# A change to a kernel

A Trainium2 kernel in Tile for eight cores. Each change is traced through the code before it is run; then its result is given, and at the end why.

## The inputs

From the reference program:

~~~python
kernel_name = 'mk_decoder_preln_d1_seqx_r8_d85b9a'
~~~

The reference program's inputs, by name, type and shape, before any split over the cores:

~~~text
x: bfloat16 [16, 56, 128]
ctx_1024: bfloat16 [16, 1500, 128]
fside_BxS2_0: bfloat16 [16, 1500]
L0_attn_qkv_w: bfloat16 [384, 128]
L0_attn_qkv_b: bfloat16 [384]
L0_attn_proj_w: bfloat16 [128, 128]
L0_attn_proj_b: bfloat16 [128]
L0_xattn_Wq: bfloat16 [128, 128]
L0_xattn_Wk: bfloat16 [128, 128]
L0_xattn_Wv: bfloat16 [128, 128]
L0_xattn_Wo: bfloat16 [128, 128]
L0_ffn_Wg: bfloat16 [128, 32]
L0_ffn_W1: bfloat16 [32, 128, 64]
L0_ffn_W2: bfloat16 [32, 64, 128]
L0_ffn_W3: bfloat16 [32, 128, 64]
L0_ffn_Ws1: bfloat16 [128, 128]
L0_ffn_Ws2: bfloat16 [128, 128]
L0_ffn_Ws3: bfloat16 [128, 128]
~~~

## The kernel

This version passes the check below. Lines that stand in the diff are not repeated here, as marked.

~~~python
import math
from concourse import mybir
import concourse.bass as bass
F32 = mybir.dt.float32
BF = mybir.dt.bfloat16
I32 = mybir.dt.int32
ACT = mybir.ActivationFunctionType
ALU = mybir.AluOpType
AX = mybir.AxisListType
NB, S, D, H, HD = 2, 56, 128, 16, 8
SK, KC, NCH = 1500, 125, 12
NE, HE, NP = 32, 64, 17
T = NB * S
SCALE = 1.0 / math.sqrt(HD)
EPS = 1e-5
def input_shard_spec():
    ax = ("core_a", "core_b", "hbm")
    return {
        "x": (ax, None, None),
        "ctx_1024": (ax, None, None),
        "fside_BxS2_0": (ax, None),
    }
def kernel(tc, ins, outs):
    nc = tc.nc
    out = outs[0]
    with (
        tc.sbuf_pool(name="const", bufs=1) as cp,
        tc.sbuf_pool(name="work", bufs=1) as wp,
# ... lines 29 to 108 stand in the diff
        nc.vector.bn_aggr(mv[:], st[:])
        rs1 = wp.tile([T, 1], F32, name="rs1")
        nc.scalar.activation(rs1[:], mv[:, 1:2], ACT.Ln, bias=epsT[0:T])
# ... lines 112 to 121 stand in the diff
        wT = cp.tile([128, 3, D], BF, name="wT")
        wtP = ps_sc()
# ... lines 124 to 149 stand in the diff
            for r in range(2):
                nc.tensor.matmul(sP[64 * b:64 * b + 64, r, 0:448], lhsT=kT[64 * r:64 * r + 64, 64 * b:64 * b + 64],
# ... lines 152 to 221 stand in the diff
            vP = ps_ms()
            nc.tensor.matmul(vP[:, 0:n], lhsT=onesD[:], rhs=sq[:], start=True, stop=True)
            rs = wp.tile([128, n], F32, name="rs" + tag)
            nc.scalar.activation(rs[:], vP[:, 0:n], ACT.Ln, bias=epsT[:])
            nc.scalar.activation(rs[:], rs[:], ACT.Exp, scale=-0.5)
            return rs
# ... lines 228 to 326 stand in the diff
~~~

## The check

Each version is built for the chip and then run in the instruction-level simulator with its race detector on. The run must end, and the outputs must be finite and agree with the reference within bounds. A version can fail by a data race, a semaphore race, a deadlock, NaN or inf, wrong values, a read of memory that it has not written, or a refusal by the build. The simulator fills memory that was never written with NaN and refuses most reads of bytes that still belong to an earlier tile. Tile gives a tile its slot at its first write; tiles of one tag take their slots in the order in which the code first writes them, while other ready work may be reordered; a deadlock over slots is found when the kernel is built. The race detector takes semaphore waits and drains, with what follows from them, as order. Queue order serves between TensorE's matmuls and transposes, except in the row-tile case below; on another engine it does not order a compute instruction's write after an earlier compute instruction's read, whatever the distance. It also counts as data races, when nothing orders them, two engines on one PSUM bank and 32-partition quadrant, reads included; two matmuls from different row tiles of one tiling mode into one bank and quadrant; and two Pool instructions in which different Q7 cores both read or both write the same 16 partitions, the cores being counted from each operand's start partition. A wait on an engine's compute instruction covers its earlier compute instructions. Most reads of SBUF or PSUM bytes last written under another tensor's name are refused, padding included.

## Change 1, to the kernel above

~~~diff
--- before.py
+++ after.py
@@ -29,80 +29,52 @@
         tc.sbuf_pool(name="rot", bufs=4) as rp,
         tc.psum_pool(name="ps", bufs=2) as pp,
     ):
-        def ps_sc():
-            return pp.tile([128, 2, 512], F32, name="sc", tag="sc")
+        def ps_sc(dt=F32):
+            return pp.tile([128, 2, 512 if dt == F32 else 1024], dt, name="sc", tag="sc")
         def ps_ms():
             return pp.tile([128, 512], F32, name="ms", tag="ms")
         def ps_acc():
             return pp.tile([128, 512], F32, name="acc", tag="acc")
+        nc.scalar.preload_act_table_set("natural_log_exp_and_others")
         xN = cp.tile([T, D], BF, name="xN")
         nc.sync.dma_start(out=xN[:], in_=ins["x"][:, :, :].rearrange("b s d -> (b s) d"))
         qkvN = cp.tile([128, 3, D], BF, name="qkvN")
         nc.scalar.dma_start(out=qkvN[:], in_=ins["L0_attn_qkv_w"][:, :].rearrange("(c e) d -> e c d", c=3))
+        ctxN = cp.tile([KC, NB, NCH, D], BF, name="ctxN")
+        nc.sync.dma_start(out=ctxN[:, 0], in_=ins["ctx_1024"][0].rearrange("(p c) d -> p c d", c=NCH))
         qb = cp.tile([128, 1], BF, name="qb")
         bvr = cp.tile([1, D], BF, name="bvr")
         pbr = cp.tile([1, D], BF, name="pbr")
         qkvb = ins["L0_attn_qkv_b"]
+        wN = cp.tile([128, 5, D], BF, name="wN")
+        nc.sync.dma_start(out=wN[:, 1], in_=ins["L0_xattn_Wk"][:, :])
+        nc.sync.dma_start(out=wN[:, 2], in_=ins["L0_xattn_Wv"][:, :])
+        nc.sync.dma_start(out=wN[:, 0], in_=ins["L0_attn_proj_w"][:, :])
+        nc.sync.dma_start(out=wN[:, 3], in_=ins["L0_xattn_Wq"][:, :])
+        idI = cp.tile([128, 128], I32, name="idI")
+        nc.gpsimd.iota(idI[:], pattern=[[1, 128]], base=0, channel_multiplier=-1)
+        hI = cp.tile([128, 16], I32, name="hI")
+        nc.gpsimd.iota(hI[:], pattern=[[-8, 16]], base=0, channel_multiplier=1)
+        epsT = cp.tile([128, 1], F32, name="epsT")
+        nc.vector.memset(epsT[:], EPS)
+        vld = cp.tile([1, 128], BF, name="vld")
+        nc.vector.memset(vld[:], 1.0)
+        nc.vector.memset(vld[:, 56:64], 0.0)
+        nc.vector.memset(vld[:, 120:128], 0.0)
+        ones1 = cp.tile([1, T], BF, name="ones1")
+        nc.vector.memset(ones1[:], 1.0)
+        onesD = cp.tile([128, 128], BF, name="onesD")
+        nc.vector.memset(onesD[:], 1.0 / D)
+        xnT = wp.tile([128, NB, 64], BF, name="xnT")
+        nc.vector.memset(xnT[:], 0.0)
+        IC = cp.tile([128, 256], BF, name="IC")
+        ident = IC[:, 0:128]
+        nc.vector.tensor_scalar(ident, idI[:], 0.0, None, ALU.is_equal)
+        biasN = cp.tile([KC, NB, NCH], BF, name="biasN")
+        nc.gpsimd.dma_start(out=biasN[:], in_=ins["fside_BxS2_0"][:, :].rearrange("b (p c) -> p b c", c=NCH))
         nc.gpsimd.dma_start(out=qb[:], in_=qkvb[0:128].rearrange("(p o) -> p o", o=1))
         nc.gpsimd.dma_start(out=bvr[:], in_=qkvb[256:384].rearrange("(o p) -> o p", o=1))
         nc.gpsimd.dma_start(out=pbr[:], in_=ins["L0_attn_proj_b"][:].rearrange("(o p) -> o p", o=1))
-        ctxN = cp.tile([KC, NB, NCH, D], BF, name="ctxN")
-        nc.sync.dma_start(out=ctxN[:, 0], in_=ins["ctx_1024"][0].rearrange("(p c) d -> p c d", c=NCH))
-        wN = cp.tile([128, 5, D], BF, name="wN")
-        for i, (n, q) in enumerate((
-            ("L0_attn_proj_w", nc.scalar), ("L0_xattn_Wk", nc.sync), ("L0_xattn_Wv", nc.sync),
-            ("L0_xattn_Wq", nc.scalar), ("L0_xattn_Wo", nc.sync))):
-            q.dma_start(out=wN[:, i], in_=ins[n][:, :])
-        nc.sync.dma_start(out=ctxN[:, 1], in_=ins["ctx_1024"][1].rearrange("(p c) d -> p c d", c=NCH))
-        biasN = cp.tile([KC, NB, NCH], BF, name="biasN")
-        nc.gpsimd.dma_start(out=biasN[:], in_=ins["fside_BxS2_0"][:, :].rearrange("b (p c) -> p b c", c=NCH))
-        wgN = cp.tile([128, NE], BF, name="wgN")
-        nc.sync.dma_start(out=wgN[:], in_=ins["L0_ffn_Wg"][:, :])
-        w1 = cp.tile([128, NP * 128], BF, name="w1")
-        w3 = cp.tile([128, NP * 128], BF, name="w3")
-        w2 = cp.tile([128, NP, D], BF, name="w2")
-        for wt, n, ns in ((w1, "L0_ffn_W1", "L0_ffn_Ws1"), (w3, "L0_ffn_W3", "L0_ffn_Ws3")):
-            nc.sync.dma_start(out=wt[:, 0:128], in_=ins[ns][:, :])
-            nc.sync.dma_start(out=wt[:, 128:].rearrange("d (e h) -> d e h", h=HE),
-                              in_=ins[n][:, :, :].rearrange("e d h -> d e h"))
-        nc.sync.dma_start(out=w2[:, 0], in_=ins["L0_ffn_Ws2"][:, :])
-        nc.sync.dma_start(out=w2[:, 1:], in_=ins["L0_ffn_W2"][:, :, :].rearrange("(p a) h d -> (a h) p d", a=2))
-        idI = cp.tile([128, 128], I32, name="idI")
-        nc.gpsimd.iota(idI[:], pattern=[[1, 128]], base=0, channel_multiplier=-1)
-        IC = cp.tile([128, 256], BF, name="IC")
-        ident = IC[:, 0:128]
-        nc.vector.tensor_scalar(ident, idI[:], 0.0, None, ALU.is_equal)
-        nc.vector.tensor_scalar(IC[:, 128:256], ident, 1.0 / D, None, ALU.subtract)
-        hI = cp.tile([128, 16], I32, name="hI")
-        nc.gpsimd.iota(hI[:], pattern=[[-8, 16]], base=0, channel_multiplier=1)
-        m16 = cp.tile([128, 16], F32, name="m16")
-        nc.vector.tensor_scalar(m16[:], hI[:], 0.0, None, ALU.is_ge)
-        nc.vector.scalar_tensor_tensor(m16[:], hI[:], 7.0, m16[:], ALU.is_le, ALU.mult)
-        m8 = cp.tile([128, 8], F32, name="m8")
-        nc.vector.tensor_tensor(m8[:], m16[:, 0:8], m16[:, 8:16], ALU.add)
-        m4 = cp.tile([128, 4], F32, name="m4")
-        nc.vector.tensor_tensor(m4[:], m8[:, 0:4], m8[:, 4:8], ALU.add)
-        m8x = cp.tile([128, 8, T], BF, name="m8x")
-        nc.gpsimd.tensor_copy(m8x[:], m8[:].unsqueeze(2).to_broadcast([128, 8, T]))
-        onesD = cp.tile([128, 128], BF, name="onesD")
-        nc.gpsimd.memset(onesD[:], 1.0 / D)
-        vld = cp.tile([1, 128], BF, name="vld")
-        nc.gpsimd.memset(vld[:], 1.0)
-        nc.gpsimd.memset(vld[:, 56:64], 0.0)
-        nc.gpsimd.memset(vld[:, 120:128], 0.0)
-        ones1 = cp.tile([1, T], BF, name="ones1")
-        nc.gpsimd.memset(ones1[:], 1.0)
-        epsT = cp.tile([128, 1], F32, name="epsT")
-        nc.gpsimd.memset(epsT[:], EPS)
-        dmP = ps_ms()
-        nc.tensor.matmul(dmP[:, 0:32], lhsT=vld[:], rhs=ones1[:, 0:32], start=True, stop=True)
-        denM = cp.tile([128, 32], BF, name="denM")
-        nc.vector.tensor_copy(denM[:], dmP[:, 0:32])
-        pbc = cp.tile([1, D], BF, name="pbc")
-        pbs = cp.tile([1, 1], F32, name="pbs")
-        nc.vector.reduce_sum(pbs[:], pbr[:], axis=AX.X)
-        nc.vector.tensor_scalar(pbs[:], pbs[:], 1.0 / D, None, ALU.mult)
-        nc.vector.tensor_scalar(pbc[:], pbr[:], pbs[:, 0:1], None, ALU.subtract)
         st = wp.tile([T, 6], F32, name="st")
         mv = wp.tile([T, 2], F32, name="mv")
         nc.vector.bn_stats(st[:], xN[:])
@@ -112,10 +84,6 @@
         nc.scalar.activation(rs1[:], rs1[:], ACT.Exp, scale=-0.5)
         xn = wp.tile([T, D], BF, name="xn")
         nc.vector.tensor_scalar(xn[:], xN[:], mv[:, 0:1], rs1[:, 0:1], ALU.subtract, ALU.mult)
-        xcN = wp.tile([T, D], BF, name="xcN")
-        nc.vector.tensor_scalar(xcN[:], xN[:], mv[:, 0:1], None, ALU.subtract)
-        xnT = wp.tile([128, NB, 64], BF, name="xnT")
-        nc.gpsimd.memset(xnT[:], 0.0)
         xnP = ps_ms()
         nc.tensor.matmul(xnP[:, 0:T], lhsT=xn[:], rhs=ident[0:T, 0:T], start=True, stop=True)
         nc.vector.tensor_copy(xnT[:, :, 0:S], xnP[:, 0:T].rearrange("p (b s) -> p b s", b=NB))
@@ -124,26 +92,40 @@
         for i in range(3):
             nc.tensor.matmul(wtP[:, 0, i * 128:(i + 1) * 128], lhsT=qkvN[:, i], rhs=ident, start=True, stop=True)
         nc.scalar.copy(wT[:].rearrange("p c d -> p (c d)"), wtP[:, 0, 0:384])
+        m16 = cp.tile([128, 16], F32, name="m16")
+        nc.vector.tensor_scalar(m16[:], hI[:], 0.0, None, ALU.is_ge)
+        nc.vector.scalar_tensor_tensor(m16[:], hI[:], 7.0, m16[:], ALU.is_le, ALU.mult)
+        m8 = cp.tile([128, 8], F32, name="m8")
+        nc.vector.tensor_tensor(m8[:], m16[:, 0:8], m16[:, 8:16], ALU.add)
+        m4 = cp.tile([128, 4], F32, name="m4")
+        nc.vector.tensor_tensor(m4[:], m8[:, 0:4], m8[:, 4:8], ALU.add)
+        m8x = cp.tile([128, 8, S], BF, name="m8x")
+        nc.gpsimd.tensor_copy(m8x[:], m8[:].unsqueeze(2).to_broadcast([128, 8, S]))
+        dmP = ps_acc()
+        nc.tensor.matmul(dmP[:, 0:32], lhsT=vld[:], rhs=ones1[:, 0:32], start=True, stop=True)
+        denM = cp.tile([128, 32], BF, name="denM")
+        nc.vector.tensor_copy(denM[:], dmP[:, 0:32])
+        nc.vector.tensor_scalar(IC[:, 128:256], ident, 1.0 / D, None, ALU.subtract)
         qP = ps_sc()
         xf = xnT[:].rearrange("p b s -> p (b s)")
         nc.tensor.matmul(qP[:, 0, 0:128], lhsT=wT[:, 0], rhs=xf, start=True, stop=True)
-        nc.tensor.matmul(qP[:, 0, 128:256], lhsT=wT[:, 1], rhs=xf, start=True, stop=True)
-        nc.tensor.matmul(qP[:, 0, 256:384], lhsT=xf, rhs=wT[:, 2], start=True, stop=False)
-        nc.tensor.matmul(qP[:, 0, 256:384], lhsT=vld[:], rhs=bvr[:], start=False, stop=True)
+        nc.tensor.matmul(qP[:, 1, 0:128], lhsT=wT[:, 1], rhs=xf, start=True, stop=True)
+        nc.tensor.matmul(qP[:, 1, 256:384], lhsT=xf, rhs=wT[:, 2], start=True, stop=False)
+        nc.tensor.matmul(qP[:, 1, 256:384], lhsT=vld[:], rhs=bvr[:], start=False, stop=True)
         qT = wp.tile([128, T], BF, name="qT")
         kT = wp.tile([128, 128], BF, name="kT")
         vS = wp.tile([128, D], BF, name="vS")
         nc.vector.tensor_scalar(qT[:].rearrange("p (b s) -> p b s", b=NB),
                                 qP[:, 0, 0:128].rearrange("p (b s) -> p b s", b=NB)[:, :, 0:S],
                                 qb[:, 0:1], None, ALU.add)
-        nc.scalar.copy(kT[:], qP[:, 0, 128:256])
-        nc.scalar.copy(vS[:], qP[:, 0, 256:384])
+        nc.scalar.copy(kT[:], qP[:, 1, 0:128])
+        nc.scalar.copy(vS[:], qP[:, 1, 256:384])
         qbd1 = wp.tile([128, NB, 8, S], BF, name="qbd1")
         def blockdiag(dst, src):
             for b in range(NB):
                 nc.vector.tensor_tensor(
                     dst[:, b], src[:, b * S:(b + 1) * S].unsqueeze(1).to_broadcast([128, 8, S]),
-                    m8x[:, :, 0:S], ALU.mult)
+                    m8x[:], ALU.mult)
         blockdiag(qbd1, qT)
         sP = ps_sc()
         for b in range(NB):
@@ -152,70 +134,51 @@
                                  rhs=qbd1[64 * r:64 * r + 64, b].rearrange("p h s -> p (h s)"), start=True, stop=True)
         p1 = wp.tile([128, 896], BF, name="p1")
         nc.scalar.activation(p1[:].rearrange("p (r n) -> p r n", r=2), sP[:, :, 0:448], ACT.Exp, scale=SCALE)
-        def pv(acc, lhs, den, p, rows, first, last):
+        def pv_half(o, lhs, p, rows, start, stop):
             for g in range(4):
                 pr = slice(32 * g, 32 * g + 32)
-                rhs = p[rows, 224 * g:224 * g + 224]
-                nc.tensor.matmul(acc[pr, 0:224], lhsT=lhs[rows, pr], rhs=rhs, start=first, stop=last, skip_group_check=True,
-                                 tile_position=(rows.start, 32 * g))
-            for g in range(4):
-                pr = slice(32 * g, 32 * g + 32)
-                rhs = p[rows, 224 * g:224 * g + 224]
-                nc.tensor.matmul(acc[pr, 224:448], lhsT=den[rows, 0:32], rhs=rhs, start=False, stop=last, skip_group_check=True,
-                                 tile_position=(rows.start, 32 * g))
+                l = lhs[rows, pr] if lhs.shape[-1] == 128 else lhs[rows, 0:32]
+                nc.tensor.matmul(o[pr, :], lhsT=l, rhs=p[rows, 224 * g:224 * g + 224],
+                                 start=start, stop=stop, skip_group_check=True, tile_position=(rows.start, 32 * g))
+        aD, aU = ps_sc(), ps_sc()
+        for b in range(NB):
+            pv_half(aD[:, b, 0:224], denM, p1, slice(64 * b, 64 * b + 64), True, True)
+        for b in range(NB):
+            pv_half(aU[:, b, 0:224], vS, p1, slice(64 * b, 64 * b + 64), True, True)
         un1 = wp.tile([128, 4, NB, S], BF, name="un1")
-        for b in range(NB):
-            acc = ps_acc()
-            pv(acc, vS, denM, p1, slice(64 * b, 64 * b + 64), True, True)
-            r = rp.tile([128, 4, S], F32, name="rec")
-            nc.vector.reciprocal(r[:], acc[:, 224:448].rearrange("p (h s) -> p h s", h=4))
-            nc.vector.tensor_tensor(un1[:, :, b], acc[:, 0:224].rearrange("p (h s) -> p h s", h=4), r[:], ALU.mult)
+        ri = wp.tile([128, NB, 224], F32, name="ri")
+        nc.scalar.activation(ri[:], aD[:, :, 0:224], ACT.Ln)
+        nc.scalar.activation(ri[:], ri[:], ACT.Exp, scale=-1.0)
+        for b in range(NB):
+            nc.vector.tensor_tensor(un1[:, :, b], aU[:, b, 0:224].rearrange("p (h s) -> p h s", h=4),
+                                    ri[:, b].rearrange("p (h s) -> p h s", h=4), ALU.mult)
         PM = cp.tile([128, 4, 256], BF, name="PM")
         OM = cp.tile([128, 4, 256], BF, name="OM")
-        for wi, dst in ((0, PM), (4, OM)):
-            tP = ps_ms()
+        def masked_w(dst, wi):
+            tP = ps_acc()
             nc.tensor.matmul(tP[:, 0:256], lhsT=wN[:, wi], rhs=IC[:], start=True, stop=True)
+            tS = wp.tile([128, 256], BF, name="tS%d" % wi)
+            nc.vector.tensor_copy(tS[:], tP[:, 0:256])
             for h in range(4):
-                nc.scalar.mul(dst[:, h], tP[:, 0:256], m4[:, h:h + 1])
-        wT2 = cp.tile([128, 3, D], BF, name="wT2")
-        tP = ps_ms()
-        for i in range(3):
-            nc.tensor.matmul(tP[:, i * 128:(i + 1) * 128], lhsT=wN[:, 1 + i], rhs=ident, start=True, stop=True)
-        nc.scalar.copy(wT2[:].rearrange("p c d -> p (c d)"), tP[:, 0:384])
-        ctxT = cp.tile([128, NB, NCH * KC], BF, name="ctxT")
-        KT = cp.tile([128, NB, NCH * KC], BF, name="KT")
-        V = cp.tile([KC, NB, NCH, D], BF, name="V")
-        eb = cp.tile([KC, NB, NCH], F32, name="eb")
-        nc.scalar.activation(eb[:], biasN[:], ACT.Exp)
-        ebB = cp.tile([KC, NB, NCH, 32], BF, name="ebB")
-        nc.gpsimd.tensor_copy(ebB[:], eb[:].unsqueeze(3).to_broadcast([KC, NB, NCH, 32]))
-        for b in range(NB):
-            for q in range(3):
-                tb = pp.tile([128, 4, 128], BF, name="msb", tag="ms")
-                for j in range(4):
-                    c = 4 * q + j
-                    nc.tensor.transpose(tb[:, j, 0:KC], ctxN[:, b, c], ident[0:KC, 0:KC])
-                cs = slice(500 * q, 500 * q + 500)
-                nc.vector.tensor_copy(ctxT[:, b, cs].rearrange("p (j k) -> p j k", j=4), tb[:, :, 0:KC])
-                kv = ps_ms()
-                nc.tensor.matmul(kv[:, 0:500], lhsT=wT2[:, 0], rhs=ctxT[:, b, cs], start=True, stop=True)
-                nc.scalar.copy(KT[:, b, cs], kv[:, 0:500])
-                vp = ps_ms()
-                for j in range(4):
-                    c = 4 * q + j
-                    nc.tensor.matmul(vp[0:KC, 128 * j:128 * j + 128], lhsT=ctxT[:, b, c * KC:(c + 1) * KC],
-                                     rhs=wT2[:, 1], start=True, stop=True)
-                nc.vector.tensor_tensor(V[:, b, 4 * q:4 * q + 4], vp[0:KC].rearrange("p (j d) -> p j d", j=4),
-                                        eb[:, b, 4 * q:4 * q + 4].unsqueeze(2).to_broadcast([KC, 4, D]), ALU.mult)
+                nc.gpsimd.tensor_scalar(dst[:, h], tS[:], m4[:, h:h + 1], 1.0, ALU.mult, ALU.mult)
+        masked_w(PM, 0)
+        pbc = cp.tile([1, D], BF, name="pbc")
+        pbs = cp.tile([1, 1], F32, name="pbs")
+        nc.vector.reduce_sum(pbs[:], pbr[:], axis=AX.X)
+        nc.vector.tensor_scalar(pbs[:], pbs[:], 1.0 / D, None, ALU.mult)
+        nc.vector.tensor_scalar(pbc[:], pbr[:], pbs[:, 0:1], None, ALU.subtract)
+        xcN = wp.tile([T, D], BF, name="xcN")
+        nc.vector.tensor_scalar(xcN[:], xN[:], mv[:, 0:1], None, ALU.subtract)
         xP = ps_ms()
-        for k, (src, br) in enumerate(((xN, pbr), (xcN, pbc))):
+        for k, (src, br) in enumerate(((xcN, pbc), (xN, pbr))):
             o = xP[:, k * T:(k + 1) * T]
-            nc.tensor.matmul(o, lhsT=src[:], rhs=ident[0:T, 0:T], start=True, stop=False)
-            nc.tensor.matmul(o, lhsT=br[:], rhs=ones1[:], start=False, stop=False)
+            nc.tensor.matmul(o, lhsT=src[:], rhs=ident[0:T, 0:T], start=k == 0, stop=False, skip_group_check=True)
+            nc.tensor.matmul(o, lhsT=br[:], rhs=ones1[:], start=False, stop=False, skip_group_check=True)
+        for k in range(2):
             for h in range(4):
-                nc.tensor.matmul(o, lhsT=PM[:, h, k * 128:k * 128 + 128],
-                                 rhs=un1[:, h].rearrange("p b s -> p (b s)"), start=False, stop=h == 3)
-        xc1 = xP[:, T:2 * T]
+                nc.tensor.matmul(xP[:, k * T:(k + 1) * T], lhsT=PM[:, h, 128 - k * 128:256 - k * 128],
+                                 rhs=un1[:, h].rearrange("p b s -> p (b s)"), start=False, stop=h == 3, skip_group_check=True)
+        xc1 = xP[:, 0:T]
         def rstd(xc, n, tag):
             sq = wp.tile([128, n], BF, name="sq" + tag)
             nc.scalar.activation(sq[:], xc, ACT.Square)
@@ -228,99 +191,181 @@
         xh = wp.tile([128, T], BF, name="xh")
         nc.vector.tensor_copy(xh[:], xc1)
         rs2 = rstd(xc1, T, "2")
-        xl = wp.tile([128, T], BF, name="xl")
-        nc.vector.tensor_tensor(xl[:], xc1, xh[:], ALU.subtract)
-        x1T = wp.tile([128, T], F32, name="x1T")
-        nc.vector.tensor_copy(x1T[:], xP[:, 0:T])
-        q2P = ps_ms()
+        wT2 = cp.tile([128, 3, D], BF, name="wT2")
+        q2P = ps_acc()
         nc.tensor.matmul(q2P[:, 0:T], lhsT=wT2[:, 2], rhs=xh[:], start=True, stop=True)
         q2 = wp.tile([128, T], BF, name="q2")
         nc.vector.tensor_tensor(q2[:], q2P[:, 0:T], rs2[:], ALU.mult)
         qbd2 = wp.tile([128, NB, 8, S], BF, name="qbd2")
         blockdiag(qbd2, q2)
-        yO = wp.tile([S, NB, D], BF, name="yO")
-        for b in range(NB):
-            acc = ps_acc()
-            for c in range(NCH):
-                sc = ps_sc()
-                for r in range(2):
-                    nc.tensor.matmul(sc[0:KC, r, 0:448], lhsT=KT[64 * r:64 * r + 64, b, c * KC:(c + 1) * KC],
-                                     rhs=qbd2[64 * r:64 * r + 64, b].rearrange("p h s -> p (h s)"), start=True, stop=True)
-                pt = rp.tile([KC, 896], BF, name="pt")
-                nc.scalar.activation(pt[:].rearrange("p (r n) -> p r n", r=2), sc[0:KC, :, 0:448], ACT.Exp, scale=SCALE)
-                pv(acc, V[:, b, c], ebB[:, b, c], pt, slice(0, KC), c == 0, c == NCH - 1)
-            r = rp.tile([128, 4, S], F32, name="rec")
-            nc.vector.reciprocal(r[:], acc[:, 224:448].rearrange("p (h s) -> p h s", h=4))
-            un = wp.tile([128, 4, S], BF, name="un%d" % b)
-            nc.vector.tensor_tensor(un[:], acc[:, 0:224].rearrange("p (h s) -> p h s", h=4), r[:], ALU.mult)
-            bs = slice(b * S, b * S + S)
-            x2P = ps_ms()
-            nc.tensor.matmul(x2P[:, S:2 * S], lhsT=ident, rhs=xh[:, bs], start=True, stop=False)
-            nc.tensor.matmul(x2P[:, S:2 * S], lhsT=ident, rhs=xl[:, bs], start=False, stop=False)
+        tP = ps_ms()
+        for i in range(3):
+            nc.tensor.matmul(tP[:, i * 128:(i + 1) * 128], lhsT=wN[:, 1 + i], rhs=ident, start=True, stop=True)
+        nc.vector.tensor_copy(wT2[:].rearrange("p c d -> p (c d)"), tP[:, 0:384])
+        ctxT = cp.tile([128, NB, NCH * KC], BF, name="ctxT")
+        KT = cp.tile([128, NB, NCH * KC], BF, name="KT")
+        V = cp.tile([KC, NB, NCH, D], BF, name="V")
+        eb = cp.tile([KC, NB, NCH], F32, name="eb")
+        nc.scalar.activation(eb[:], biasN[:], ACT.Exp)
+        ebB = cp.tile([KC, NB, NCH, 32], BF, name="ebB")
+        nc.gpsimd.tensor_copy(ebB[:], eb[:].unsqueeze(3).to_broadcast([KC, NB, NCH, 32]))
+        def kv_side(b, wide):
+            for q in range(3):
+                if wide:
+                    tb = ps_sc(BF)[:, 0, 0:512].rearrange("p (j k) -> p j k", j=4)
+                else:
+                    tb = pp.tile([128, 4, 128], BF, name="msb", tag="ms")
+                for j in range(4):
+                    nc.tensor.transpose(tb[:, j, 0:KC], ctxN[:, b, 4 * q + j], ident[0:KC, 0:KC])
+                cs = slice(500 * q, 500 * q + 500)
+                nc.vector.tensor_copy(ctxT[:, b, cs].rearrange("p (j k) -> p j k", j=4), tb[:, :, 0:KC])
+                kv = ps_sc()[:, 0] if wide else ps_ms()
+                nc.tensor.matmul(kv[:, 0:500], lhsT=wT2[:, 0], rhs=ctxT[:, b, cs], start=True, stop=True)
+                (nc.scalar.copy if wide else nc.vector.tensor_copy)(KT[:, b, cs], kv[:, 0:500])
+                vp = ps_sc()[:, 0] if wide else ps_ms()
+                for j in range(4):
+                    c = 4 * q + j
+                    nc.tensor.matmul(vp[0:KC, 128 * j:128 * j + 128], lhsT=ctxT[:, b, c * KC:(c + 1) * KC],
+                                     rhs=wT2[:, 1], start=True, stop=True)
+                nc.vector.tensor_tensor(V[:, b, 4 * q:4 * q + 4], vp[0:KC].rearrange("p (j d) -> p j d", j=4),
+                                        eb[:, b, 4 * q:4 * q + 4].unsqueeze(2).to_broadcast([KC, 4, D]), ALU.mult)
+        kv_side(0, True)
+        nc.sync.dma_start(out=ctxN[:, 1], in_=ins["ctx_1024"][1].rearrange("(p c) d -> p c d", c=NCH))
+        nc.sync.dma_start(out=wN[:, 4], in_=ins["L0_xattn_Wo"][:, :])
+        wgN = cp.tile([128, NE], BF, name="wgN")
+        nc.sync.dma_start(out=wgN[:], in_=ins["L0_ffn_Wg"][:, :])
+        w1 = cp.tile([128, NP * 128], BF, name="w1")
+        w3 = cp.tile([128, NP * 128], BF, name="w3")
+        w2 = cp.tile([128, NP, D], BF, name="w2")
+        for wt, n, ns in ((w1, "L0_ffn_W1", "L0_ffn_Ws1"), (w3, "L0_ffn_W3", "L0_ffn_Ws3")):
+            nc.sync.dma_start(out=wt[:, 0:128], in_=ins[ns][:, :])
+            nc.sync.dma_start(out=wt[:, 128:].rearrange("d (e h) -> d e h", h=HE),
+                              in_=ins[n][:, :, :].rearrange("e d h -> d e h"))
+        nc.sync.dma_start(out=w2[:, 0], in_=ins["L0_ffn_Ws2"][:, :])
+        nc.sync.dma_start(out=w2[:, 1:], in_=ins["L0_ffn_W2"][:, :, :].rearrange("(p a) h d -> (a h) p d", a=2))
+        xl = wp.tile([128, T], BF, name="xl")
+        x1T = wp.tile([128, T], F32, name="x1T")
+        un = [wp.tile([128, 4, S], BF, name="un%d" % b) for b in range(NB)]
+        accs = [None, None]
+        def scores(b, c):
+            sc = ps_sc()
+            for r in range(2):
+                nc.tensor.matmul(sc[0:KC, r, 0:448], lhsT=KT[64 * r:64 * r + 64, b, c * KC:(c + 1) * KC],
+                                 rhs=qbd2[64 * r:64 * r + 64, b].rearrange("p h s -> p (h s)"), start=True, stop=True)
+            return sc
+        def expo(sc):
+            pt = rp.tile([KC, 896], BF, name="pt")
+            nc.scalar.activation(pt[:].rearrange("p (r n) -> p r n", r=2), sc[0:KC, :, 0:448], ACT.Exp, scale=SCALE)
+            return pt
+        steps = [(b, c) for b in range(NB) for c in range(NCH)]
+        scq = [scores(*steps[0]), scores(*steps[1])]
+        for i, (b, c) in enumerate(steps):
+            if c == 0:
+                accs[b] = ps_acc()
+            pt = expo(scq.pop(0))
+            if i + 2 < len(steps):
+                scq.append(scores(*steps[i + 2]))
+            pv_half(accs[b][:, 0:224], V[:, b, c], pt, slice(0, KC), c == 0, c == NCH - 1)
+            pv_half(accs[b][:, 224:448], ebB[:, b, c], pt, slice(0, KC), False, c == NCH - 1)
+            if i == 0:
+                nc.vector.tensor_tensor(xl[:], xc1, xh[:], ALU.subtract)
+                nc.vector.tensor_copy(x1T[:], xP[:, T:2 * T])
+                kv_side(1, False)
+                masked_w_late = True
+            if c == NCH - 1:
+                r = wp.tile([128, 4, S], F32, name="rec%d" % b)
+                rv = accs[b][:, 224:448].rearrange("p (h s) -> p h s", h=4)
+                if b == 0:
+                    nc.vector.reciprocal(r[:], rv)
+                else:
+                    nc.scalar.activation(r[:], rv, ACT.Ln)
+                    nc.scalar.activation(r[:], r[:], ACT.Exp, scale=-1.0)
+                nc.vector.tensor_tensor(un[b][:], accs[b][:, 0:224].rearrange("p (h s) -> p h s", h=4), r[:], ALU.mult)
+                if b == 0:
+                    tP = ps_ms()
+                    nc.tensor.matmul(tP[:, 0:256], lhsT=wN[:, 4], rhs=IC[:], start=True, stop=True)
+                    tS = wp.tile([128, 256], BF, name="tS4")
+                    nc.vector.tensor_copy(tS[:], tP[:, 0:256])
+                    for h in range(4):
+                        nc.gpsimd.tensor_scalar(OM[:, h], tS[:], m4[:, h:h + 1], 1.0, ALU.mult, ALU.mult)
+        x2P = ps_ms()
+        nc.tensor.matmul(x2P[:, 0:T], lhsT=ident, rhs=xh[:], start=True, stop=False, skip_group_check=True)
+        nc.tensor.matmul(x2P[:, 0:T], lhsT=ident, rhs=xl[:], start=False, stop=False, skip_group_check=True)
+        for b in range(NB):
             for h in range(4):
-                nc.tensor.matmul(x2P[:, S:2 * S], lhsT=OM[:, h, 128:256], rhs=un[:, h], start=False, stop=h == 3)
+                nc.tensor.matmul(x2P[:, b * S:b * S + S], lhsT=OM[:, h, 128:256], rhs=un[b][:, h], start=False, stop=h == 3,
+                                 skip_group_check=True)
+        for b in range(NB):
             for h in range(4):
-                nc.tensor.matmul(x2P[:, 0:S], lhsT=OM[:, h, 0:128], rhs=un[:, h], start=h == 0, stop=h == 3)
-            rs3 = rstd(x2P[:, S:2 * S], S, "3%d" % b)
-            xn3 = wp.tile([128, S], BF, name="xn3%d" % b)
-            nc.vector.tensor_tensor(xn3[:], x2P[:, S:2 * S], rs3[:], ALU.mult)
-            x2 = wp.tile([128, S], F32, name="x2%d" % b)
-            nc.vector.tensor_tensor(x2[:], x2P[:, 0:S], x1T[:, bs], ALU.add)
-            x2h = wp.tile([128, 2, S], BF, name="x2h%d" % b)
-            nc.gpsimd.tensor_copy(x2h[:, 0], x2[:])
-            nc.gpsimd.tensor_tensor(x2h[:, 1], x2[:], x2h[:, 0], ALU.subtract)
-            lP = ps_ms()
-            nc.tensor.matmul(lP[0:S, 0:NE], lhsT=xn3[:], rhs=wgN[:], start=True, stop=True)
-            L = wp.tile([S, NE], F32, name="L%d" % b)
-            nc.vector.tensor_copy(L[:], lP[0:S, 0:NE])
-            mx = wp.tile([S, 8], F32, name="mx%d" % b)
-            nc.vector.max(mx[:], L[:])
-            nm = wp.tile([S, 1], F32, name="nm%d" % b)
-            nc.vector.tensor_scalar(nm[:], mx[:, 0:1], -1.0, None, ALU.mult)
-            ex = wp.tile([S, NE], F32, name="ex%d" % b)
-            sm = wp.tile([S, 1], F32, name="sm%d" % b)
-            nc.scalar.activation(ex[:], L[:], ACT.Exp, bias=nm[:], accum_out=sm[:])
-            nc.vector.reciprocal(sm[:], sm[:])
-            nc.vector.scalar_tensor_tensor(ex[:], L[:], mx[:, 3:4], ex[:], ALU.is_ge, ALU.mult)
-            wt = wp.tile([S, NE], BF, name="wt%d" % b)
-            nc.vector.tensor_scalar(wt[:], ex[:], sm[:, 0:1], None, ALU.mult)
-            g = wp.tile([128, NP, S], BF, name="g%d" % b)
-            for lo, n in ((0, 9), (9, 8)):
-                w = n * S
-                h1 = ps_ms()
-                for p in range(n):
-                    nc.tensor.matmul(h1[:, p * S:p * S + S], lhsT=w1[:, (lo + p) * 128:(lo + p + 1) * 128], rhs=xn3[:],
+                nc.tensor.matmul(x2P[:, T + b * S:T + b * S + S], lhsT=OM[:, h, 0:128], rhs=un[b][:, h], start=False,
+                                 stop=h == 3, skip_group_check=True)
+        rs3 = rstd(x2P[:, 0:T], T, "3")
+        nc.scalar.preload_act_table_set("silu_and_others")
+        xn3 = wp.tile([128, T], BF, name="xn3")
+        nc.vector.tensor_tensor(xn3[:], x2P[:, 0:T], rs3[:], ALU.mult)
+        mP = ps_acc()
+        nc.tensor.matmul(mP[0:T, 0:NE], lhsT=xn3[:], rhs=wgN[:], start=True, stop=True)
+        h1s = ps_acc()
+        nc.tensor.matmul(h1s[:, 0:T], lhsT=w1[:, 0:128], rhs=xn3[:], start=True, stop=True)
+        nc.tensor.matmul(h1s[:, 128:128 + T], lhsT=w3[:, 0:128], rhs=xn3[:], start=True, stop=True)
+        L = wp.tile([T, NE], F32, name="L")
+        nc.vector.tensor_copy(L[:], mP[0:T, 0:NE])
+        mx = wp.tile([T, 8], F32, name="mx")
+        nc.vector.max(mx[:], L[:])
+        nm = wp.tile([T, 1], F32, name="nm")
+        nc.vector.tensor_scalar(nm[:], mx[:, 0:1], -0.5, None, ALU.mult)
+        th = wp.tile([T, NE], F32, name="th")
+        nc.scalar.activation(th[:], L[:], ACT.Tanh, bias=nm[:], scale=0.5)
+        e1 = wp.tile([T, NE], F32, name="e1")
+        nc.vector.tensor_scalar(e1[:], th[:], -1.0, 1.0, ALU.mult, ALU.add)
+        nc.vector.reciprocal(e1[:], e1[:])
+        sm = wp.tile([T, 1], F32, name="sm")
+        nc.vector.scalar_tensor_tensor(e1[:], th[:], 1.0, e1[:], ALU.add, ALU.mult, accum_out=sm[:])
+        nc.vector.reciprocal(sm[:], sm[:])
+        nc.vector.scalar_tensor_tensor(e1[:], L[:], mx[:, 3:4], e1[:], ALU.is_ge, ALU.mult)
+        wt = wp.tile([T, NE], BF, name="wt")
+        nc.vector.tensor_scalar(wt[:], e1[:], sm[:, 0:1], None, ALU.mult)
+        g = wp.tile([128, NP, T], BF, name="g")
+        ss = wp.tile([128, T], BF, name="ss")
+        nc.scalar.activation(ss[:], h1s[:, 0:T], ACT.Silu)
+        nc.vector.tensor_tensor(g[:, 0], ss[:], h1s[:, 128:128 + T], ALU.mult)
+        x2 = wp.tile([128, T], F32, name="x2")
+        nc.vector.tensor_tensor(x2[:], x2P[:, T:2 * T], x1T[:], ALU.add)
+        x2h = wp.tile([128, 2, T], BF, name="x2h")
+        nc.gpsimd.tensor_copy(x2h[:, 0], x2[:])
+        nc.gpsimd.tensor_tensor(x2h[:, 1], x2[:], x2h[:, 0], ALU.subtract)
+        hh = []
+        W = 4 * T
+        for q in range(4):
+            hP = ps_sc()
+            for k, w in enumerate((w1, w3)):
+                for j in range(4):
+                    p = 1 + 4 * q + j
+                    nc.tensor.matmul(hP[:, k, j * T:(j + 1) * T], lhsT=w[:, p * 128:(p + 1) * 128], rhs=xn3[:],
                                      start=True, stop=True)
-                e1 = rp.tile([128, 9 * S], F32, name="e1")
-                nc.scalar.activation(e1[:, 0:w], h1[:, 0:w], ACT.Exp, scale=-1.0)
-                s1 = rp.tile([128, 9 * S], F32, name="s1")
-                nc.vector.tensor_scalar(e1[:, 0:w], e1[:, 0:w], 1.0, None, ALU.add)
-                nc.vector.reciprocal(e1[:, 0:w], e1[:, 0:w])
-                nc.vector.tensor_tensor(s1[:, 0:w], h1[:, 0:w], e1[:, 0:w], ALU.mult)
-                h3 = ps_ms()
-                for p in range(n):
-                    nc.tensor.matmul(h3[:, p * S:p * S + S], lhsT=w3[:, (lo + p) * 128:(lo + p + 1) * 128], rhs=xn3[:],
-                                     start=True, stop=True)
-                g1 = g[:, lo:lo + n].rearrange("p a s -> p (a s)")
-                nc.vector.tensor_tensor(g1, s1[:, 0:w], h3[:, 0:w], ALU.mult)
-                f = 1 if lo == 0 else 0
-                wb = ps_ms()
-                for p in range(f, n):
-                    for k in range(2):
-                        e0 = 2 * (lo + p - 1) + k
-                        nc.tensor.matmul(wb[64 * k:64 * k + 64, p * S:p * S + S], lhsT=wt[:, e0:e0 + 1].to_broadcast([S, HE]),
-                                         rhs=ident[0:S, 0:S], start=True, stop=True)
-                nc.vector.tensor_tensor(g1[:, f * S:w], g1[:, f * S:w], wb[:, f * S:w], ALU.mult)
-            yP = ps_ms()
-            nc.tensor.matmul(yP[0:S, 0:D], lhsT=x2h[:, 0], rhs=ident, start=True, stop=False)
-            nc.tensor.matmul(yP[0:S, 0:D], lhsT=x2h[:, 1], rhs=ident, start=False, stop=False)
-            for p in range(NP):
-                nc.tensor.matmul(yP[0:S, 0:D], lhsT=g[:, p], rhs=w2[:, p], start=False, stop=p == NP - 1)
-            nc.vector.tensor_copy(yO[:, b], yP[0:S, 0:D])
-        every = wp.tile([S, 8, NB, D], BF, name="every")
+            wb = ps_ms()
+            for j in range(4):
+                for k in range(2):
+                    e0 = 2 * (4 * q + j) + k
+                    nc.tensor.matmul(wb[64 * k:64 * k + 64, j * T:(j + 1) * T], lhsT=wt[:, e0:e0 + 1].to_broadcast([T, HE]),
+                                     rhs=ident[0:T, 0:T], start=True, stop=True)
+            sg = rp.tile([128, W], BF, name="sg")
+            nc.scalar.activation(sg[:], hP[:, 0, 0:W], ACT.Silu)
+            wbs = rp.tile([128, W], BF, name="wbs")
+            nc.scalar.copy(wbs[:], wb[:, 0:W])
+            gq = g[:, 1 + 4 * q:5 + 4 * q].rearrange("p a s -> p (a s)")
+            nc.vector.tensor_tensor(sg[:], sg[:], hP[:, 1, 0:W], ALU.mult)
+            nc.vector.tensor_tensor(gq, sg[:], wbs[:], ALU.mult)
+        yP = ps_acc()
+        nc.tensor.matmul(yP[0:T, 0:D], lhsT=x2h[:, 0], rhs=ident, start=True, stop=False)
+        nc.tensor.matmul(yP[0:T, 0:D], lhsT=x2h[:, 1], rhs=ident, start=False, stop=False)
+        for p in range(NP):
+            nc.tensor.matmul(yP[0:T, 0:D], lhsT=g[:, p], rhs=w2[:, p], start=False, stop=p == NP - 1)
+        yO = wp.tile([T, D], BF, name="yO")
+        nc.vector.tensor_copy(yO[:], yP[0:T, 0:D])
+        every = wp.tile([T, 8, D], BF, name="every")
         with tc.collective(replica_groups=[list(range(8))], shared_outs=[every[:]], sems=1) as cc:
             (recv,) = cc.sems
-            cc.remote_dma_broadcast_einops(every[:].rearrange("p r b d -> p r (b d)"), yO[:].rearrange("p b d -> p (b d)"),
-                                           remote_sem=recv, repeat="R p f -> S p R f")
+            cc.remote_dma_broadcast_einops(every[:], yO[:], remote_sem=recv, repeat="R p f -> S p R f")
             cc.wait_inc(recv, 16, acquire=[every[:]])
-        nc.sync.dma_start(out=out[:, :, :].rearrange("g s d -> s g d"), in_=every[:].rearrange("p r b d -> p (r b) d"))
+        nc.sync.dma_start(out=out[:, :, :].rearrange("(r b) s d -> (b s) r d", b=NB), in_=every[:])
~~~

### Trace

1. The hunks in order.
 - Hunk 1: `ps_sc` gains a dtype. A table preload is added. The loads are reordered and `ctxN[:, 1]`, `wN[:, 4]` and the FFN weights leave the head. Small memsets move from Pool to Vector. The masks and `pbc` leave.
 - Hunk 2: `xcN` and the `xnT` memset move.
 - Hunk 3: the masks, `m8x` at width S, `dmP` on tag `acc`, the second half of `IC`; K and V projections go to bank 1 of `qP`.
 - Hunk 4: `pv_half` replaces `pv`; `aD`, `aU` on tag `sc`; the reciprocal becomes Ln and Exp; `masked_w` uses `acc` and Pool; `xP` halves swap; the wT2 transposes and the K/V loop leave.
 - Hunk 5: `q2P` moves to `acc` with `wT2` declared beside it, then the wT2 transposes, `kv_side`, late loads, a two-deep score pipeline, merged batches in the FFN, a new router softmax, and output of shape [T, 8, D].

2. PSUM size: `sc` is 2 x 512 x 4 = 4096 bytes, two banks, with two buffers: four banks. The BF form is 2 x 1024 x 2 = 4096 bytes, the same. `ms` and `acc` take two banks each. The total is 8 of 8, so nothing overflows.

3. Early reads. `ident` is written from `idI`, whose iota stands above it. `xnT` is memset before the copy into columns 0:56 of each 64. `IC[:, 128:256]` is written in hunk 3, before `masked_w(PM, 0)` reads `rhs=IC[:]`. `m4` and `m8x` are written before `masked_w` and `blockdiag`. `pbc`, `pbs` and `xcN` precede the `xP` loop. `wN[:, 0]` is loaded in the head. These close.

4. `aD`, `aU = ps_sc(), ps_sc()`: can the four row-tiled matmul groups collide? For b=0, `rows` is 0:64 and writes `aD[:, 0]`; for b=1, rows 64:128 write `aD[:, 1]`. The second index steps one 2 KiB bank, so each row tile has its own bank. Of two matmuls, the PSUM page of the Trainium skill makes only those from different row tiles of one tiling mode in one bank and quadrant collide. `aD` takes `qP`'s slot and `aU` takes `sP`'s once `p1` is written. No cycle appears.

5. `xP`: k=0 opens with `start=k == 0`, which clears the bits of the whole bank over the quadrants written. k=1 uses `start=False`, so its first matmul finds clear bits in columns 112:224 and overwrites, and later ones add. The Trainium skill's PSUM page names this idiom, first_mm only on the first matmul in a bank. PM column choice: k=0 takes 128:256 (centred), matching `xcN`; k=1 takes 0:128, matching `xN`. `xc1 = xP[:, 0:T]` is the centred half, and `x1T` reads T:2T. Consistent.

6. The q2 lines. The new order is:
 `wT2 = cp.tile([128, 3, D], BF, name="wT2")`
 `nc.tensor.matmul(q2P[:, 0:T], lhsT=wT2[:, 2], rhs=xh[:], start=True, stop=True)`
 then `q2`, `blockdiag(qbd2, q2)`, and only afterwards
 `nc.vector.tensor_copy(wT2[:].rearrange("p c d -> p (c d)"), tP[:, 0:384])`.
 Question: does any line write `wT2[:, 2]` before the matmul? The name occurs in the printed code at its declaration, in this matmul, in the copy, and in `kv_side` (slices 0 and 1). The `for i in range(3)` transposes write `tP`, not `wT2`. In the old code the declaration and the `nc.scalar.copy` stood ahead of the `xP` loop; that block was removed and reissued below the consumer. The omitted region here is only lines inside `rstd`, which is printed separately and does not touch `wT2`.

7. Could the scheduler put the copy first? Tile draws dependencies from access history in program order. At the matmul there is no earlier writer, so no read-after-write edge exists; when the copy comes, the earlier read gives a write-after-read edge, which holds the copy behind the matmul. Reordering therefore cannot repair it. `wT2` is also a single-buffer tile, given its slot at its first write, which is this copy, so at the matmul the tile holds no written bytes at all. The read is of memory never written. If the access were allowed through, the NaN fill would enter `q2`, `qbd2` and every score; if the builder waits for the slot, read and write wait on each other. The direct description is an unwritten read.

8. Remaining places. `scores` two ahead: steps 0 and 1 hold both `sc` slots; `expo(scq.pop(0))` of step 0 is issued before `scores(steps[2])`, so the slot is freed by an instruction already ahead; at i=12 step 14 takes the slot of step 12 likewise, and i=22 and 23 add none. K for b=1 is written by `kv_side(1, False)` at i=0, while the first b=1 score is written at i=10. That closes.

9. `ms` during the loop: `xP` lives until `xl` and `x1T` at i=0, which stand before `kv_side(1, False)`. `vP` of `rstd` and `tP` pass through the other slot. `acc`: `q2P`, `accs[0]`, `accs[1]`, `mP`, `h1s`, `yP` each follow the last read of the tile two earlier. No slot cycle shows.

10. Accumulation in `accs`: V columns at c=0 carry start over each quadrant before the four denominator matmuls with `start=False`, and columns are disjoint. `x2P` follows the same pattern: start only on the first `xh` matmul over 0:T, the second half overwriting cleared bits.

11. Softmax: `th` is tanh((L - max)/2), so (1+th)/(1-th) equals exp(L - max), with the divisor at least 1; finite. Output: merging (b s) works because the b stride is S times the s stride. Pool `tensor_scalar` reads `tS` in SBUF, so it avoids PSUM. Whether Tanh shares the silu set is not stated by the Trainium skill.

12. Weighing: the one certain fault is `wT2[:, 2]` used as a stationary operand ahead of its only writer, on every schedule. No race or build-space fault precedes it. The forecast is a refused read of never-written memory; a builder cycle over the slot, or NaN, are lesser possible faces of the same fault.

Verdict before the run: it reads memory that it has not written, or goes out of bounds (chance of passing: 3 in 100).

### Result

The version read memory that it had not written, or went out of bounds.

~~~text
concourse.bass_interp.WorkerFailure: Worker process crashed during simulation: 1 (exit code 1), 2 (exit code 1), 3 (exit code 1), 4 (exit code 1), 5 (exit code 1), 6 (exit code 1), 7 (exit code 1), 8 (exit code 1)
Worker 1 raised RuntimeError: Attempt to read data for sbuf tensor wT2_260 (id: 48) accessed memory that's uninitialized
(The other workers' errors are in this exception's `raised`, and on stderr.)
~~~

## Trying a fix

Step 6 of the trace found this fault: the message's uninitialized sbuf tensor `wT2_260` (id 48) is the tile `wT2`, first read by the `q2P` matmul ahead of its only writer. Moving the three transposes and their copy before that matmul supplies the missing write.

~~~diff
--- before.py
+++ after.py
@@ -193,4 +193,8 @@
         rs2 = rstd(xc1, T, "2")
         wT2 = cp.tile([128, 3, D], BF, name="wT2")
+        tP = ps_ms()
+        for i in range(3):
+            nc.tensor.matmul(tP[:, i * 128:(i + 1) * 128], lhsT=wN[:, 1 + i], rhs=ident, start=True, stop=True)
+        nc.vector.tensor_copy(wT2[:].rearrange("p c d -> p (c d)"), tP[:, 0:384])
         q2P = ps_acc()
         nc.tensor.matmul(q2P[:, 0:T], lhsT=wT2[:, 2], rhs=xh[:], start=True, stop=True)
@@ -199,8 +203,4 @@
         qbd2 = wp.tile([128, NB, 8, S], BF, name="qbd2")
         blockdiag(qbd2, q2)
-        tP = ps_ms()
-        for i in range(3):
-            nc.tensor.matmul(tP[:, i * 128:(i + 1) * 128], lhsT=wN[:, 1 + i], rhs=ident, start=True, stop=True)
-        nc.vector.tensor_copy(wT2[:].rearrange("p c d -> p (c d)"), tP[:, 0:384])
         ctxT = cp.tile([128, NB, NCH * KC], BF, name="ctxT")
         KT = cp.tile([128, NB, NCH * KC], BF, name="KT")
~~~

The copy now writes all three slices of `wT2` before the `q2P` matmul and `kv_side` read them, and `wN[:, 1]` to `wN[:, 3]` are loaded in the head. Tag `ms` keeps its order: `xP`, `vP`, `tP`, so no slot or space is added. The remaining risk is a fault behind this one, in the new softmax with `accum_out`, the activation table sets or the merged output, none of which the failed run is known to have reached. Chance of passing: 84 in 100.

The patched version passed the check.

The pass confirms that the write of `wT2` missing ahead of `q2P` was the only fault the check reports; the version was not run on a chip. It cures the fault and adds no order beyond the copy's result being awaited. The transposes' `tP` still waits for `vP`'s slot. By the code, a place before `xP = ps_ms()`, as before the change, would avoid that wait.

## Why change 1 failed

Bytes must be written, in code order, before most instructions read them, a matmul's operands included; the check lists a read of memory that the version has not written as a failure, and its message reports one. Before the change, `nc.scalar.copy(wT2[:].rearrange("p c d -> p (c d)"), tP[:, 0:384])` stood ahead of every reader: the K and V matmuls of the K/V loop and the `q2P` matmul.

On a chip (not run) the matmul would multiply `xh` by whatever the SBUF held, so `q2`, `qbd2` and the cross-attention scores would be wrong: real harm, by the code.

The trace in hindsight. Steps 6 and 7 decided the case, and both hold. The failed run also settles the slot doubt of step 7: the build finished, and the simulator refused the read.

The patched version leaves the scores issued two ahead, the `xP` and `accs` accumulation, and the new softmax with its `Tanh` as they were. Its pass shows that the check finds no fault in them.

To carry over. When a block that fills a tile is moved later, or a reader of the tile is moved earlier, look for a write of each slice in code order before that first read.
